# A change to a kernel

A Trainium2 kernel in raw Bass. Each change is traced through the code before it is run; then its result is given, and at the end why.

## The inputs

From the reference program:

~~~python
kernel_name = 'mk_seq_preln_d1_jaxref_r4_3ba65b'
~~~

The reference program's inputs, by name, type and shape:

~~~text
L0_attn_x: float32 [32, 512, 256]
L0_attn_Wq: float32 [256, 256]
L0_attn_bq: float32 [256]
L0_attn_Wk: float32 [256, 256]
L0_attn_bk: float32 [256]
L0_attn_Wv: float32 [256, 256]
L0_attn_bv: float32 [256]
L0_attn_Wo: float32 [256, 256]
L0_attn_bo: float32 [256]
L0_attn_W1: float32 [256, 1024]
L0_attn_b1: float32 [1024]
L0_attn_W2: float32 [1024, 256]
L0_attn_b2: float32 [256]
L0_attn_ln1_w: float32 [256]
L0_attn_ln1_b: float32 [256]
L0_attn_ln2_w: float32 [256]
L0_attn_ln2_b: float32 [256]
L0_ffn_tile_sigs: float32 [8, 32]
L0_ffn_W: float32 [8, 256, 256]
L0_ffn_b: float32 [8, 256]
~~~

## The kernel

This version passes the check below. Parts that the changes do not touch are left out, as marked.

~~~python
from contextlib import ExitStack
import math
import numpy as np
import concourse.bass as bass
from concourse import mybir
F32 = mybir.dt.float32
F32R = mybir.dt.float32r
I32 = mybir.dt.int32
U32 = mybir.dt.uint32
ALU = mybir.AluOpType
ACT = mybir.ActivationFunctionType
AX_X = mybir.AxisListType.X
P = 128
NB, L, D = 32, 512, 256
NT = L // P
KD = D // P
NH, HD = 16, 16
NPAIR = NH // 2
DFF = 1024
NM = DFF // P
NE, DPOS = 8, 32
# ... lines 22 to 25 left out
LOWEST = float(np.finfo(np.float32).min)
VW = HD + 1
MAX_AT = 6
SCORES_AT = ((0, 0), (0, 1), (0, 2), (0, 3), (1, 0))
# ... lines 30 to 43 stand in the diff
MAX_ROW = 3 * HD
def shape_constants():
    r = np.arange(P)
    parts = {}
    parts["ident"] = np.eye(P)
    q, k = r[:, None], r[None, :]
    parts["mask"] = np.concatenate([np.where(k >= q, 0.0, MASKED), np.where(k <= q, 0.0, MASKED)], 1)
    for name, stack, part in (("sel_qh", Q_STACK, "hi"), ("sel_ql", Q_STACK, "lo"),
# ... lines 52 to 59 left out
        parts[name] = m.reshape(P, -1)
    kcol = np.zeros((P, 1))
    for par in range(2):
        kcol[64 * par + MAX_ROW:64 * par + MAX_ROW + 2] = -1.0
    parts["minus_one_rows"] = kcol
# ... lines 65 to 73 stand in the diff
    div = np.exp((np.arange(0, DPOS, 2, dtype=np.float32) *
                  np.float32(-math.log(10000.0) / DPOS)).astype(np.float64)).astype(np.float32)
    ang = pos * div
    code = np.zeros((L, DPOS), np.float32)
    code[:, 0::2], code[:, 1::2] = np.sin(ang), np.cos(ang)
    codeT = np.zeros((P, L))
    codeT[:DPOS] = code.T
    parts["position_code"] = codeT
    at, cols = {}, 0
    for name, a in parts.items():
        at[name] = (cols, cols + a.shape[1])
        cols += a.shape[1]
    return np.ascontiguousarray(np.concatenate(list(parts.values()), 1).astype(np.float32)), at
def build(nc, x, Wq, bq, Wk, bk, Wv, bv, Wo, bo, W1, b1, W2, b2, ln1_w, ln1_b, ln2_w, ln2_b,
          sigs, We, be, consts, at, scratch, out):
    ctx = ExitStack()
    with ctx:
        def sb(name, shape, dt=F32):
            return ctx.enter_context(nc.sbuf_tensor(name, shape, dt))
        def sem(name):
            return ctx.enter_context(nc.semaphore(name))
        score_bank = [ctx.enter_context(nc.psum_tensor(f"score_bank{i}", [P, 512], F32)) for i in range(4)]
        ffn_bank = [ctx.enter_context(nc.psum_tensor(f"ffn_bank{i}", [P, 512], F32)) for i in range(2)]
        mix_bank = [ctx.enter_context(nc.psum_tensor(f"mix_bank{i}", [P, 512], F32)) for i in range(2)]
        input_bank = score_bank[0:2]
        select_bank = [score_bank[0:2] + ffn_bank, ffn_bank + score_bank[2:4]]
        ident = sb("ident", [P, P])
# ... lines 101 to 109 left out
        w2 = sb("w2", [P, NM, D])
# ... lines 111 to 116 left out
        x_in = sb("x_in", [P, NT, D])
# ... lines 118 to 123 left out
        nT_h = sb("nT_h", [P, KD, L], F32R)
        nT_l = sb("nT_l", [P, KD, L], F32R)
        qk_h = sb("qk_h", [P, 2, L], F32R)
        qk_l = sb("qk_l", [P, 2, L], F32R)
        q_pad = sb("q_pad", [P, NPAIR, 2, L], F32R)
        k_stack = sb("k_stack", [P, NPAIR, L], F32R)
        v_ones = sb("v_ones", [P, NT, NH * VW + HD])
        probs = sb("probs", [P, 4, 7 * 2 * P])
        ctxT = sb("ctxT", [P, 4, L])
        cn_h = sb("cn_h", [P, KD, L], F32R)
        cn_l = sb("cn_l", [P, KD, L], F32R)
# ... lines 135 to 143 left out
        mv2 = sb("mv2", [P, NT, 2])
        var1 = sb("var1", [P, 2, NT])
        scale1 = sb("scale1", [P, 2, NT])
        minus_mean1 = sb("minus_mean1", [P, NT])
# ... lines 148 to 161 stand in the diff
        wqkv_raw = staged[:, 0:KD * 3 * D].rearrange("p (k n) -> p k n", k=KD)
        wo_raw = staged[:, 1536:1536 + KD * D].rearrange("p (k n) -> p k n", k=KD)
        w1_raw = staged[:, 2048:2048 + KD * DFF].rearrange("p (k n) -> p k n", k=KD)
        route = staged[:, 4096:4096 + 1024]
        ncst = consts.shape[1]
        cst = stage2[:, 0:ncst]
        assert ncst <= NM * L
        def const(name):
            return cst[:, at[name][0]:at[name][1]]
        LEAD = 1
        loaded = sem("loaded")
        dve_step = sem("dve_step")
        pool_step = sem("pool_step")
        setup_mm = sem("setup_mm")
        setup_dve = sem("setup_dve")
        ready = sem("ready")
        PER = {}
        def counted(name, n):
            s = sem(name)
            PER[id(s)] = n
            return s
        x_loaded = counted("x_loaded", 16)
        x_used = counted("x_used", 1)
# ... lines 185 to 210 left out
        ctxq_ready = counted("ctxq_ready", NT)
# ... lines 212 to 222 left out
        n2Tl_done = counted("n2Tl_done", KD)
        up_ready = counted("up_ready", NM)
# ... lines 225 to 231 stand in the diff
        bn1_step = counted("bn1_step", NT)
        maxhi_step = counted("maxhi_step", 4)
# ... lines 234 to 237 left out
        sign_done = sem("sign_done")
        def until(eng, s, b, k):
            eng.wait_ge(s, b * PER[id(s)] + k)
        passed = {"DVE": sem("passed_by_dve"), "Pool": sem("passed_by_pool")}
        def apart(eng, name):
# ... lines 243 to 254 stand in the diff
        p2_rstd = sem("p2_rstd")
# ... lines 256 to 283 stand in the diff
                                     .rearrange("p (c e) -> p c e", e=NE) for i in (0, 32, 64))
        r_small = route[:, at_small + 96:at_small + 108].rearrange("p (a c) -> p a c", c=NT)
# ... lines 286 to 293 stand in the diff
        def col(v, n):
# ... lines 295 to 302 stand in the diff
            sp.dma_start(x_in[:, :, :], x_rows[0]).then_inc(x_loaded, 16)
            sp.dma_start(cst, consts).then_inc(loaded, 16)
            sp.dma_start(wqkv_raw[:, :, 0:D], Wq.rearrange("(k p) n -> p k n", p=P)).then_inc(loaded, 16)
            sp.dma_start(wqkv_raw[:, :, D:2 * D], Wk.rearrange("(k p) n -> p k n", p=P)).then_inc(loaded, 16)
            sp.dma_start(wqkv_raw[:, :, 2 * D:], Wv.rearrange("(k p) n -> p k n", p=P)).then_inc(loaded, 16)
            sp.dma_start(wo_raw, Wo.rearrange("(k p) n -> p k n", p=P)).then_inc(loaded, 16)
            sp.dma_start(w1_raw, W1.rearrange("(k p) n -> p k n", p=P)).then_inc(loaded, 16)
            sp.dma_start(w2[:, :, :], W2.rearrange("(k p) n -> p k n", p=P)).then_inc(loaded, 16)
            sp.dma_start(qkv_bias[:, 0:2], col(bq, 2), allow_slow_non_contiguous=True).then_inc(loaded, 16)
            sp.dma_start(qkv_bias[:, 2:4], col(bk, 2), allow_slow_non_contiguous=True).then_inc(loaded, 16)
            sp.dma_start(qkv_bias[:, 4:6], col(bv, 2), allow_slow_non_contiguous=True).then_inc(loaded, 16)
            sp.dma_start(b1_col[:, :], col(b1, NM), allow_slow_non_contiguous=True).then_inc(loaded, 16)
            for i, v in enumerate((ln1_w, ln1_b, ln2_w, ln2_b)):
                sp.dma_start(ln_col[:, i, :], col(v, KD), allow_slow_non_contiguous=True).then_inc(loaded, 16)
            for row, v in ((bo_row, bo), (b2_row, b2)):
                sp.dma_start(row[:, :], v.partition_broadcast(P)).then_inc(loaded, 16)
            sp.dma_start(route[0:DPOS, 0:NE], sigs.rearrange("t p -> p t"), allow_slow_non_contiguous=True).then_inc(loaded, 16)
            sp.dma_start(ident[:, :], consts[:, at["ident"][0]:at["ident"][1]]).then_inc(loaded, 16)
            def attention(b, ahead):
                if ahead:
                    until(sp, x_used, b, 1)
                    sp.dma_start(x_in[:, :, :], x_rows[b + 1]).then_inc(x_loaded, 16)
                for half in range(2):
                    until(sp, maxT_done, b, half + 1)
                    for par in range(2):
                        for part in range(2):
                            row = 64 * par + MAX_ROW + part
                            src = 8 * par + 4 * part
                            sp.dma_start(
                                q_pad[row:row + 1, 4 * half:4 * half + 4, par, :].bitcast(F32),
# ... lines 333 to 341 stand in the diff
            with sp.Fori(1, NB - 1) as b:
                attention(b, True)
                finish(b - 1)
# ... lines 345 to 355 stand in the diff
            nc.gpsimd.memset(minus_half[:, :, :], -0.5).then_inc(pool_step, 1)
            nc.gpsimd.memset(eps_col[:, :], EPS).then_inc(pool_step, 1)
            nc.gpsimd.memset(all_ones[:, :].bitcast(F32), 1.0).then_inc(pool_step, 1)
            nc.gpsimd.memset(q_pad[:, :, :, :].bitcast(F32), 0.0).then_inc(pool_step, 1)
            pool.wait_ge(pool_step, 1)
            nc.gpsimd.memset(v_ones[:, :, 0:NH * VW].rearrange("p t (h w) -> p t h w", w=VW)[:, :, :, 0:1],
# ... lines 362 to 381 left out
            def norm2(c):
# ... lines 383 to 388 left out
                for t in range(NT):
                    nc.gpsimd.tensor_scalar(normed[:, t, :], x2[:, t, :], minus_mean2[:, t:t + 1], scale2[:, t:t + 1],
                                            ALU.add, ALU.mult).then_inc(n2_ready, 1)
            def residual2(c):
                until(pool, n2_ready, c, NT)
                apart(pool, "Pool")
                nc.gpsimd.tensor_tensor(x2[:, :, :], x2[:, :, :], x_b2[:, :, :], ALU.add).then_inc(residual_ready, 1)
            def residuals(b):
# ... lines 397 to 399 left out
                for t in range(NT):
                    nc.gpsimd.tensor_tensor(x_b2[:, t, :], x_in[:, t, :], b2_row[:, :], ALU.add)
                for t in range(NT):
                    last = nc.gpsimd.tensor_scalar(x1[:, t, :], x_in[:, t, :], minus_mean1[:, t:t + 1],
                                                   scale1[:, 0, t:t + 1], ALU.add, ALU.mult)
                last.then_inc(x_used, 1)
                until(pool, x_used, b, 1)
                apart(pool, "Pool")
# ... lines 408 to 413 stand in the diff
                    apart(pool, "Pool")
                    blocks = probs[:, p % 4, 0:12 * P].rearrange("p (a h q) -> p a h q", h=2, q=P)
                    same, after = blocks[:, :, 0, :], blocks[:, :, 1, :]
                    last = probs[:, p % 4, 12 * P:14 * P].rearrange("p (a q) -> p a q", q=P)
                    for part, n, sign in ((same, 6, 1), (last, 2, 1), (after, 6, -1)):
                        done = nc.gpsimd.affine_select(
                            out=part, in_=part, compare_op=ALU.is_ge, fill=0.0,
# ... lines 421 to 429 left out
            with pool.Fori(1, NB - 1) as b:
                norm2(b - 1)
# ... lines 432 to 475 stand in the diff
            nc.scalar.activation(route[0:DPOS, 8:16], route[0:DPOS, 0:NE], ACT.Sign).then_inc(sign_done, 1)
            act.wait_ge(ready, 2)
            def round_banks(c, ready_sem, banks, dst, done_sem):
                for k in range(KD):
                    until(act, ready_sem, c, k + 1)
                    nc.scalar.activation(dst[:, k, :], banks[k][:, :], ACT.Copy).then_inc(done_sem, 1)
            def qk_hi(b, g):
                for i in range(2):
                    until(act, qk_ready, b, 2 * g + i + 1)
                    nc.scalar.activation(qk_h[:, i, :], ffn_bank[i][:, :], ACT.Identity,
                                         bias=qkv_bias[:, 2 * i + g:2 * i + g + 1]).then_inc(qkh_done, 1)
            def values(b):
                for u in range(2):
                    until(act, v_ready, b, u + 1)
                    dst = v_ones[:, 2 * u:2 * u + 2, 0:NH * VW].rearrange("p t (h w) -> p t h w", w=VW)[:, :, :, 1:VW]
                    nc.scalar.activation(dst, ffn_bank[u][:, :].rearrange("p (t h d) -> p t h d", t=2, d=HD),
                                         ACT.Copy).then_inc(v_done, 1)
            def stacks_out(b, pairs):
                for p in pairs:
# ... lines 495 to 497 left out
                    nc.scalar.activation(q_pad[64:P, p, 1, :], bank[64:P, :], ACT.Copy).then_inc(qsel_done, 1)
                    if p in ACT_K:
                        until(act, sel_ready, b, 2 * p + 2)
                        nc.scalar.activation(k_stack[:, p, :], select_bank[p // 4][(2 * p + 1) % 4][:, :], ACT.Identity,
                                             bias=minus_one_rows[:, 0:1]).then_inc(ksel_by_act, 1)
            def gelu(c, m):
                until(act, up_ready, c, m + 1)
                nc.scalar.activation(hidden[:, m, :], ffn_bank[m % 2][:, :], ACT.Gelu_apprx_tanh,
                                     bias=b1_col[:, m:m + 1]).then_inc(gelu_done, 1)
            def max_out(b, half):
# ... lines 508 to 510 left out
                nc.scalar.activation(maxT[:, :], mix_bank[half][0:16, :], ACT.Copy).then_inc(maxT_done, 1)
            def exps(b, p):
                for kc in range(NT):
                    until(act, sT_ready, b, NT * p + kc + 1)
                    if kc == 0 and p >= 4 and p % 2 == 0:
                        until(act, ctx_ready, b, p // 2 - 1)
# ... lines 517 to 527 stand in the diff
                    values(b)
# ... lines 529 to 535 stand in the diff
                if c is not None:
                    round_banks(c, n2T_ready, mix_bank, cn_h, n2Th_done)
# ... lines 538 to 549 left out
                if ahead:
                    round_banks(b + 1, nT_ready, input_bank, nT_h, nTh_done)
            round_banks(0, nT_ready, input_bank, nT_h, nTh_done)
            iteration(0, None, True)
            with act.Fori(1, NB - 1) as b:
# ... lines 555 to 582 stand in the diff
            def link(ins):
                steps[0] += 1
                ins.then_inc(dve_step, 1)
                dve.wait_ge(dve_step, steps[0])
            def stats(b):
                until(dve, x_loaded, b, 16)
                for t in range(NT):
                    nc.vector.bn_stats(stats1[:, t, :], x_in[:, t, :]).then_inc(bn1_step, 1)
# ... lines 591 to 629 left out
            nc.vector.tensor_tensor(r_onehot, r_cand, spread(r_small[:, 1, :]), ALU.is_equal).then_inc(setup_dve, 1)
# ... lines 631 to 638 left out
            for e in range(NE - 1):
                link(nc.vector.tensor_tensor(r_start[:, e + 1:e + 2], r_start[:, e:e + 1], r_groups[:, e:e + 1],
                                             ALU.add))
            link(nc.vector.memset(r_gexp, 0.0))
            for e in range(1, NE):
                link(nc.vector.scalar_tensor_tensor(r_gexp, const("unit_iota"), r_start[:, e:e + 1], r_gexp,
                                                    ALU.is_ge, ALU.add))
            nc.vector.tensor_copy(unit_expert[:, :], r_gexp)
            link(nc.vector.tensor_scalar(r_start, r_start, float(SLOTS), None, ALU.mult))
# ... lines 648 to 653 stand in the diff
            link(nc.vector.tensor_copy(r_small[:, 1, :], r_int[:, NT:2 * NT]))
            link(nc.vector.scalar_tensor_tensor(r_small[:, 2, :], r_small[:, 1, :], -float(SLOTS), r_small[:, 0, :],
                                                ALU.mult, ALU.add))
            for c in range(NT):
                nc.vector.tensor_scalar(r_row[:, c, :], const("slot_of_row"), r_small[:, 2, c:c + 1], None,
                                        ALU.is_equal)
                last = nc.vector.tensor_scalar(r_group[:, c, :], const("unit_iota"), r_small[:, 1, c:c + 1],
                                               const("position_plus_1")[:, c:c + 1], ALU.is_equal, ALU.mult)
# ... lines 662 to 673 stand in the diff
                until(dve, hi_done, c, k + 1)
                nc.vector.tensor_tensor(lo[:, k, :], banks[k][:, :], hi[:, k, :].bitcast(F32), ALU.subtract)\
                    .then_inc(lo_done, 1)
            def rest_of_banks(c, banks, hi, hi_done, lo, lo_done):
                for k in range(KD):
                    rest_of_bank(c, k, banks, hi, hi_done, lo, lo_done)
            def normalise(c):
                for t in range(NT):
                    until(dve, ctxq_ready, c, t + 1)
                    heads = score_bank[t][:, :].rearrange("p (h w) -> p h w", w=32)
                    nc.vector.reciprocal(inv_sum[:, t, :].unsqueeze(2), heads[:, :, 0:1]).then_inc(inv_step, 1)
# ... lines 685 to 706 left out
            def aggregate2(c):
# ... lines 708 to 714 left out
                nc.vector.tensor_scalar(var2[:, :], mv2[:, :, 1], EPS, None, ALU.add).then_inc(mv2_ready, 1)
            def k_stack_of(b, p):
# ... lines 717 to 719 left out
                nc.vector.tensor_scalar(k_stack[:, p, :], select_bank[p // 4][(2 * p + 1) % 4][:, :],
                                        minus_one_rows[:, 0:1], None, ALU.add).then_inc(ksel_done, 1)
            def head_max(b, h):
                until(dve, s_ready, b, h + 1)
                apart(dve, "DVE")
                for t in range(NT):
                    bank = score_bank[2 * (h % 2) + t // 2]
                    c0 = 2 * P * (t % 2)
                    lo = P if t == 0 else 0
                    block_ = bank[:, c0 + lo:c0 + 2 * P]
                    last = nc.vector.tensor_tensor_reduce(
                        out=block_, in0=block_, in1=mask[:, lo:2 * P],
                        scale=1.0, scalar=LOWEST, op0=ALU.add, op1=ALU.max, accum_out=row_max[:, t, h:h + 1])
                last.then_inc(max_done, 1)
            def max_split(b, half):
# ... lines 735 to 738 left out
                for par in range(2):
                    until(dve, maxhi_step, b, 2 * half + par + 1)
                    hi = max_hi[:, :, half, par, :].bitcast(F32)
# ... lines 742 to 745 left out
            def outputs(c, u):
                if u == 0:
                    until(dve, residual_ready, c, 1)
                    dve.wait_ge(y_free, LEAD + c)
                until(dve, down_ready, c, u + 1)
                nc.vector.tensor_tensor(y[:, 2 * u:2 * u + 2, :].rearrange("p t d -> p (t d)"),
                                        ffn_bank[u][:, :],
                                        x2[:, 2 * u:2 * u + 2, :].rearrange("p t d -> p (t d)"), ALU.add)\
                    .then_inc(y_done, 1)
# ... lines 755 to 775 stand in the diff
                    qk_lo(b, 0, 1)
                if c is not None:
                    normalise(c)
                if c is not None:
                    rest_of_banks(c, mix_bank, cn_h, cTh_done, cn_l, cTl_done)
# ... lines 781 to 788 left out
                    after_attention(c, 1)
                    aggregate2(c)
# ... lines 791 to 797 stand in the diff
                    qk_lo(b, 1, 1)
                    head_max(b, 1)
# ... lines 800 to 822 left out
                if b is not None:
                    save_ctx(b, 2)
                    if ahead:
                        rest_of_banks(b + 1, input_bank, nT_h, nTh_done, nT_l, nTl_done)
                    save_ctx(b, 3)
            rest_of_banks(0, input_bank, nT_h, nTh_done, nT_l, nTl_done)
            iteration(0, None, True)
            with dve.Fori(1, NB - 1) as b:
# ... lines 831 to 841 stand in the diff
                    dve.wait_ge(p2_bn, m * RUN + (j + 1))
                    apart(dve, "DVE")
# ... lines 844 to 866 stand in the diff
                    nc.vector.tensor_tensor(
                        rows_out[i % 2][:, 2 * u:2 * u + 2, :].rearrange("p t d -> p (t d)"),
# ... lines 869 to 890 stand in the diff
            pe.wait_ge(loaded, 16 * NLOAD)
            for m in range(6):
                for k in range(KD):
                    mm(score_bank[0][:, m:m + 1], wqkv_raw[:, k, P * m:P * m + P], ln_col[:, 1, k:k + 1],
# ... lines 895 to 922 left out
            def split_product(out, pairs):
                terms = [(a[0], a[2]) for a in pairs] + [(a[1], a[2]) for a in pairs] + [(a[0], a[3]) for a in pairs]
# ... lines 925 to 938 left out
            def context_to_rows(c):
                until(pe, ctx_saved, c, 4)
                for t in range(NT):
# ... lines 942 to 944 left out
                    last.then_inc(ctxq_ready, 1)
# ... lines 946 to 1003 left out
            def scores(b, h, c):
# ... lines 1005 to 1013 left out
                for t in range(NT):
                    bank = score_bank[2 * (h % 2) + t // 2]
                    c0 = 2 * P * (t % 2)
                    lo = P if t == 0 else 0
# ... lines 1018 to 1068 left out
            def context(b, g):
# ... lines 1070 to 1074 left out
                for kc in range(NT):
                    n = 2 * P if kc < NT - 1 else P
                    for j in range(4):
                        slot = 2 * (g % 2) + j // 2
                        r0 = 4 * P * kc + n * (j % 2)
                        last = mm(mix_bank[g % 2][32 * j:32 * j + 32, P * kc:P * kc + n],
                                  v_ones[:, kc, VW * (4 * g + j):VW * (4 * g + j) + 32],
                                  probs[:, slot, r0:r0 + n], start=kc == 0, stop=kc == NT - 1,
# ... lines 1083 to 1089 stand in the diff
                    if e >= 4:
                        pe.wait_ge(p2_weights, e - 3)
# ... lines 1092 to 1098 stand in the diff
                    project_qk(b, 0)
                if c is not None:
                    context_to_rows(c)
# ... lines 1102 to 1156 left out
            with pe.Fori(1, NB - 1) as b:
                iteration(b, b - 1, True)
            iteration(NB - 1, NB - 2, False)
# ... lines 1160 to 1188 stand in the diff
        "L0_ffn_tile_sigs", "L0_ffn_W", "L0_ffn_b"]
def kernel(**inputs):
# ... lines 1191 to 1194 left out
    for name in _INS:
        a = np.ascontiguousarray(inputs[name])
        arrays[f"in_{name}"] = a
        args.append(nc.dram_tensor(f"in_{name}", a.shape, mybir.dt.from_np(a.dtype), kind="ExternalInput").ap())
# ... lines 1199 to 1205 stand in the diff
    return r.results[0]["out_rows"].reshape(NB, L, D)
~~~

## The check

Each version is built for the chip and then run in the instruction-level simulator with its race detector on. The run must end, and the outputs must be finite and agree with the reference within bounds. A version can fail by a data race, a semaphore race, a deadlock, NaN or inf, wrong values, a read of memory that it has not written, or a refusal by the build. The simulator fills memory that was never written with NaN and refuses most reads of bytes that still belong to an earlier tile.

## Change 1, to the kernel above

~~~diff
--- before.py
+++ after.py
@@ -30,14 +30,13 @@
 STATS_AT = 5
 DOWN_AT = (0, 0, 1, 2, 2, 4, 6, 7)
 ACT_K = (4,)
-SLOTS = 16
-QUADS = P // SLOTS
-RUN = NB // QUADS
-assert RUN == NT
+SLOTS = 4
+RUN = 4
 DEPTH = 8
-AHEAD = 4
-NUNIT = -(-((L + NE * (SLOTS - 1)) // SLOTS) // DEPTH) * DEPTH
-NCOL = NUNIT + 2 * DEPTH
+NUNIT = -(-(-(-(L + NE * (SLOTS - 1)) // SLOTS)) // RUN)
+NCOL = (NUNIT + DEPTH) * RUN
+TAIL = NUNIT % DEPTH
+assert SLOTS * NB == P
 EMPTY = float(1 << 20)
 Q_STACK = ("hi", "lo", "hi")
 K_STACK = ("hi", "hi", "lo")
@@ -65,9 +64,8 @@
     parts["before"] = (q < k).astype(np.float32)
     parts["ones"] = np.ones((P, P))
     parts["unit_iota"] = np.broadcast_to(np.arange(NCOL), (P, NCOL))
-    parts["slot_of_row"] = np.broadcast_to(r // QUADS, (P, P))
-    parts["first_run"] = (r % QUADS - QUADS)[:, None]
-    parts["first_row"] = (L * RUN * (r % QUADS))[:, None] + L * np.arange(RUN)[None, :] - 1
+    parts["slot_of_row"] = np.broadcast_to(r // NB, (P, P))
+    parts["first_row"] = (L * (r % NB) - 1)[:, None]
     parts["position_plus_1"] = r[:, None] + P * np.arange(NT)[None, :] + 1
     parts["expert_rank"] = np.broadcast_to(NE - np.arange(NE), (P, NT, NE)).reshape(P, -1)
     pos = np.arange(L, dtype=np.float32)[:, None]
@@ -148,14 +146,14 @@
         minus_mean2 = sb("minus_mean2", [P, NT])
         var2 = sb("var2", [P, NT])
         scale2 = sb("scale2", [P, NT])
-        row_index = sb("row_index", [P, NCOL, 1 + RUN], I32)
-        gather_rows = sb("gather_rows", [P, DEPTH], I32)
+        row_index = sb("row_index", [P, NCOL], I32)
         scatter_rows = sb("scatter_rows", [P, 2, RUN], I32)
+        y_rows = sb("y_rows", [P, NT], I32)
         unit_expert = sb("unit_expert", [P, NCOL], I32)
-        unit_scale = sb("unit_scale", [P, 2, NT])
-        unit_std = sb("unit_std", [P, 2, NT])
+        unit_scale = sb("unit_scale", [P, RUN, NT])
+        unit_std = sb("unit_std", [P, RUN, NT])
         eps_col = sb("eps_col", [P, 1])
-        unit_shift = sb("unit_shift", [P, 2, NT])
+        unit_shift = sb("unit_shift", [P, RUN, NT])
         assert NH * VW + HD >= (NH - 1) * VW + 32
         staged = probs[:, :, :].rearrange("p a b -> p (a b)")
         stage2 = hidden[:, :, :].rearrange("p a b -> p (a b)")
@@ -225,7 +223,8 @@
         gelu_done = counted("gelu_done", NM)
         down_ready = counted("down_ready", 2)
         y_done = counted("y_done", 2)
-        y_stored = counted("y_stored", 16)
+        y_stored = counted("y_stored", 16 * NT)
+        y_rows_step = counted("y_rows_step", 1)
         y_free = sem("y_free")
         inv_step = counted("inv_step", NT)
         bn2_step = counted("bn2_step", NT)
@@ -243,12 +242,11 @@
             eng.sem_inc(passed[name], 1)
         p2_zeroed = sem("p2_zeroed")
         p2_raw = sem("p2_raw")
+        p2_bias_raw = sem("p2_bias_raw")
         p2_tr = sem("p2_tr")
-        p2_hi = sem("p2_hi")
         p2_bias = sem("p2_bias")
         p2_weights = sem("p2_weights")
-        p2_gather_rows = sem("p2_gather_rows")
-        p2_gather = [sem(f"p2_gather{i}") for i in range(DEPTH)]
+        p2_load = [sem(f"p2_load{i}") for i in range(DEPTH)]
         p2_bn = sem("p2_bn")
         p2_mv = sem("p2_mv")
         p2_std = sem("p2_std")
@@ -256,28 +254,39 @@
         p2_scale = sem("p2_scale")
         p2_norm = sem("p2_norm")
         p2_nT = sem("p2_nT")
-        p2_nTh = sem("p2_nTh")
-        p2_nTl = sem("p2_nTl")
+        p2_copied = sem("p2_copied")
         p2_y = sem("p2_y")
         p2_scatter_rows = sem("p2_scatter_rows")
         p2_out = sem("p2_out")
+        P2_LEAD = 4
         p2_scatter = [sem(f"p2_scatter{i}") for i in range(2)]
         HL = NE * KD * D
-        we_raw = staged[:, 0:HL].rearrange("p (e o d) -> p e o d", e=NE, o=KD)
-        pads = q_pad[:, :, :, :].rearrange("p a b c -> p (a b c)")
-        we_h = pads[:, 0:HL].rearrange("p (e k o) -> p e k o", e=NE, k=KD)
-        we_l = pads[:, HL:2 * HL].rearrange("p (e k o) -> p e k o", e=NE, k=KD)
+        def pair_of_experts(v):
+            return v.rearrange("p (e o d) -> p e o d", e=2, o=KD)
+        we_raw = [pair_of_experts(v) for v in (
+            v_ones[:, :, :].rearrange("p a b -> p (a b)")[:, 0:2 * KD * D],
+            staged[:, HL + NE * D:HL + NE * D + 2 * KD * D],
+            x_in[:, :, :].rearrange("p t d -> p (t d)"),
+            ctxT[:, :, :].rearrange("p a b -> p (a b)")[:, 0:2 * KD * D])]
+        we_T = staged[:, 0:HL]
+        we_of = we_T.rearrange("p (e k o) -> p e k o", e=NE, k=KD)
         bias_parts = k_stack[:, :, :].rearrange("p a b -> p (a b)")[:, 0:NE * D]
         bias_of = bias_parts.rearrange("p (e o) -> p e o", e=NE)
         bias_raw = staged[:, HL:HL + NE * D]
         BIAS_LO = 32
         all_ones = sb("all_ones", [P, P], F32R)
-        rows_in = [(stage2, staged)[i // AHEAD][:, RUN * D * (i % AHEAD):RUN * D * (i % AHEAD + 1)]
-                   .rearrange("p (j d) -> p j d", j=RUN) for i in range(DEPTH)]
+        unit_cols = RUN * D
+        spare = ctxT[:, :, :].rearrange("p a b -> p (a b)")
+        rows_in = [v.rearrange("p (j d) -> p j d", j=RUN) for v in
+                   [stage2[:, unit_cols * i:unit_cols * (i + 1)] for i in range(4)] +
+                   [spare[:, 0:unit_cols], spare[:, unit_cols:2 * unit_cols],
+                    x_in[:, :, :].rearrange("p t d -> p (t d)"), staged[:, HL + NE * D:HL + NE * D + unit_cols]]]
+        assert len(rows_in) == DEPTH
         rows_out = [y, x2]
         unit_normed = [normed, x1]
         p2_banks = [ffn_bank, score_bank[0:2]]
-        p2_T = [(nT_h, nT_l), (cn_h, cn_l)]
+        p2_T = [w2[:, 4 * i:4 * i + 4, :].rearrange("p m d -> p (m d)").rearrange("p (k c) -> p k c", k=KD)
+                for i in range(2)]
         b_wide = route[:, 16:16 + KD * P].rearrange("p (k n) -> p k n", k=KD)
         at_small = 16 + KD * P
         r_score, r_cand, r_onehot = (route[:, at_small + i:at_small + i + NT * NE]
@@ -286,8 +295,8 @@
         r_groups = route[:, at_small + 108:at_small + 116]
         r_start = route[:, at_small + 116:at_small + 124]
         r_gexp = route[:, at_small + 124:at_small + 124 + NCOL]
-        r_tmp = route[:, at_small + 272:at_small + 272 + NCOL]
-        assert NCOL <= 128
+        r_tmp = route[:, at_small + 300:at_small + 300 + NCOL]
+        assert 124 + NCOL <= 300 and at_small + 300 + NCOL <= 1024
         r_int = sb("r_int", [P, 8], I32)
         r_row = staged[:, 5120:5120 + NT * P].rearrange("p (c n) -> p c n", c=NT)
         r_group = staged[:, 5632:5632 + NT * NCOL].rearrange("p (c n) -> p c n", c=NT)
@@ -295,8 +304,8 @@
             return v.rearrange("(m p) -> p m", p=P)
         NLOAD = 19
         x_rows = x.rearrange("b (t p) d -> b p t d", p=P)
-        y_rows = scratch.rearrange("(t p) (b d) -> b p t d", t=NT, b=NB)
-        scratch_runs = scratch.rearrange("l (q r) -> (l q) r", q=QUADS)
+        scratch_rows = scratch.rearrange("a (b d) -> (a b) d", b=NB)
+        unit_rows = scratch.rearrange("(m j a) (b d) -> m (a b) j d", j=RUN, a=SLOTS, b=NB)
         block = ctx.enter_context(nc.Block())
         @block.sync
         def _(sp):
@@ -333,9 +342,7 @@
                                 maxT[src:src + 4, :],
                             ).then_inc(max_rows[half], 16)
             def finish(c):
-                until(sp, y_done, c, 2)
-                sp.dma_start(y_rows[c], y[:, :, :]).then_inc(y_stored, 16)
-                until(sp, y_stored, c, 16)
+                until(sp, y_stored, c, 16 * NT)
                 sp.sem_inc(y_free, 1)
             sp.sem_inc(y_free, LEAD)
             attention(0, True)
@@ -345,11 +352,30 @@
             attention(NB - 1, False)
             finish(NB - 2)
             until(sp, ctx_ready, NB - 1, 4)
-            sp.dma_start(staged[:, 0:HL].rearrange("p (e o d) -> p e o d", e=NE, o=KD),
-                         We.rearrange("e (o p) d -> p e o d", p=P)).then_inc(p2_raw, 16)
+            until(sp, x_used, NB - 1, 1)
+            for i in range(3):
+                sp.dma_start(we_raw[i], We[2 * i:2 * i + 2].rearrange("e (o p) d -> p e o d", p=P))\
+                    .then_inc(p2_raw, 16)
             for part in (0, BIAS_LO):
-                sp.dma_start(bias_raw[part:part + 1, :], be.rearrange("(a e) o -> a (e o)", a=1)).then_inc(p2_raw, 16)
+                sp.dma_start(bias_raw[part:part + 1, :], be.rearrange("(a e) o -> a (e o)", a=1))\
+                    .then_inc(p2_bias_raw, 16)
+            until(sp, ctxq_ready, NB - 1, NT)
+            sp.dma_start(we_raw[3], We[6:8].rearrange("e (o p) d -> p e o d", p=P)).then_inc(p2_raw, 16)
             finish(NB - 1)
+            sp.wait_ge(p2_tr, NE)
+            def load_unit(m, i):
+                sp.dma_start(rows_in[i], unit_rows[m]).then_inc(p2_load[i], 16)
+            for m in range(DEPTH):
+                load_unit(m, m)
+            with sp.Fori(DEPTH, NUNIT - TAIL, DEPTH) as n0:
+                for i in range(DEPTH):
+                    sp.wait_ge(p2_out, 2 * n0 + (2 * (i - DEPTH) + P2_LEAD + 2))
+                    load_unit(n0 + i, i)
+            for i in range(TAIL):
+                sp.wait_ge(p2_out, 2 * (NUNIT - TAIL + i - DEPTH) + P2_LEAD + 2)
+                load_unit(NUNIT - TAIL + i, i)
+            for i in range(DEPTH):
+                sp.wait_ge(p2_load[i], 16 * (NUNIT // DEPTH + (1 if i < TAIL else 0)))
         @block.gpsimd
         def _(pool):
             nc.gpsimd.memset(v_ones[:, :, :], 0.0).then_inc(pool_step, 1)
@@ -408,6 +434,19 @@
                 for t in range(NT):
                     last = nc.gpsimd.tensor_tensor(x1[:, t, :], x1[:, t, :], bo_row[:, :], ALU.add)
                 last.then_inc(x1_ready, 1)
+            def next_rows(c):
+                pool.wait_ge(y_free, LEAD + c)
+                apart(pool, "Pool")
+                nc.gpsimd.tensor_scalar(y_rows[:, :], y_rows[:, :], 1.0, None, ALU.add).then_inc(y_rows_step, 1)
+            def store(c):
+                until(pool, y_rows_step, c, 1)
+                apart(pool, "Pool")
+                until(pool, y_done, c, 2)
+                apart(pool, "Pool")
+                for t in range(NT):
+                    nc.gpsimd.indirect_dma_start(
+                        scratch_rows, bass.IndirectOffsetOnAxis(ap=y_rows[:, t:t + 1].bitcast(U32), axis=0),
+                        y[:, t, :], None, bounds_check=NUNIT * RUN * SLOTS * NB - 1, oob_is_err=False).then_inc(y_stored, 16)
             def masks(b):
                 for p in range(NPAIR):
                     until(pool, exp_done, b, NT * (p + 1))
@@ -432,44 +471,37 @@
                 residual2(b - 1)
                 residuals(b)
                 norm1(b + 1)
+                next_rows(b - 1)
                 masks(b)
+                store(b - 1)
             norm2(NB - 2)
             residual2(NB - 2)
             residuals(NB - 1)
+            next_rows(NB - 2)
             masks(NB - 1)
+            store(NB - 2)
             nc.gpsimd.memset(bias_parts.bitcast(F32), 0.0).then_inc(p2_zeroed, 1)
             norm2(NB - 1)
             residual2(NB - 1)
-            def gather(m, i):
-                pool.wait_ge(p2_gather_rows, m + 1)
-                apart(pool, "Pool")
-                nc.gpsimd.indirect_dma_start(
-                    rows_in[i].rearrange("p j d -> p (j d)"), None, scratch_runs,
-                    bass.IndirectOffsetOnAxis(ap=gather_rows[:, i:i + 1].bitcast(U32), axis=0),
-                    bounds_check=L * QUADS - 1, oob_is_err=False).then_inc(p2_gather[i], 16)
+            next_rows(NB - 1)
+            store(NB - 1)
             def scatter(n, i):
                 pool.wait_ge(p2_scatter_rows, n + 1)
                 apart(pool, "Pool")
-                pool.wait_ge(p2_out, 2 * n + 2)
+                pool.wait_ge(p2_out, 2 * n + (P2_LEAD + 2))
                 apart(pool, "Pool")
                 for j in range(RUN):
                     nc.gpsimd.indirect_dma_start(
                         out, bass.IndirectOffsetOnAxis(ap=scatter_rows[:, i % 2, j:j + 1].bitcast(U32), axis=0),
                         rows_out[i % 2][:, j, :], None,
                         bounds_check=NB * L - 1, oob_is_err=False).then_inc(p2_scatter[i % 2], 16)
-            until(pool, y_stored, NB - 1, 16)
-            for m in range(AHEAD):
-                gather(m, m)
-            pool.wait_ge(p2_tr, NE)
-            apart(pool, "Pool")
-            with pool.Fori(0, NUNIT, DEPTH) as n0:
+            with pool.Fori(0, NUNIT - TAIL, DEPTH) as n0:
                 for i in range(DEPTH):
-                    gather(n0 + (i + AHEAD), (i + AHEAD) % DEPTH)
                     scatter(n0 + i, i)
+            for i in range(TAIL):
+                scatter(NUNIT - TAIL + i, i)
             for i in range(2):
                 pool.wait_ge(p2_scatter[i], 16 * RUN * (NUNIT // 2))
-            for i in range(DEPTH):
-                pool.wait_ge(p2_gather[i], 16 * (NUNIT // DEPTH + (1 if i < AHEAD else 0)))
         @block.scalar
         def _(act):
             act.wait_ge(loaded, 16 * NLOAD)
@@ -517,11 +549,11 @@
                     n = 4 * P if kc < NT - 1 else 2 * P
                     nc.scalar.activation(probs[:, p % 4, 4 * P * kc:4 * P * kc + n], score_bank[kc][:, 0:n],
                                          ACT.Exp, scale=SCALE).then_inc(exp_done, 1)
-            def weights_hi():
+            def weights_out():
                 for i in range(NE):
                     act.wait_ge(p2_tr, i + 1)
-                    dst = we_h.rearrange("p e k o -> p (e k o)")[:, 512 * i:512 * i + 512]
-                    nc.scalar.activation(dst, score_bank[i % 4][:, :], ACT.Copy).then_inc(p2_hi, 1)
+                    nc.scalar.activation(we_T[:, KD * D * i:KD * D * i + KD * D], score_bank[i % 4][:, :], ACT.Copy)\
+                        .then_inc(p2_weights, 1)
             def iteration(b, c, ahead):
                 if b is not None:
                     qk_hi(b, 0)
@@ -529,7 +561,7 @@
                 if c is not None:
                     round_banks(c, cT_ready, mix_bank, cn_h, cTh_done)
                 if b is None:
-                    weights_hi()
+                    weights_out()
                 if b is not None:
                     stacks_out(b, range(0, 4))
                     qk_hi(b, 1)
@@ -555,28 +587,42 @@
                 iteration(b, b - 1, True)
             iteration(NB - 1, NB - 2, False)
             iteration(None, NB - 1, False)
+            def unit_sqrt(m, i):
+                act.wait_ge(p2_mv, m + 1)
+                nc.scalar.activation(unit_std[:, i % RUN, :], mv2[:, :, 1], ACT.Sqrt, bias=eps_col[:, :])\
+                    .then_inc(p2_std, 1)
             def unit_norm(m, i):
-                act.wait_ge(p2_mv, m + 1)
-                nc.scalar.activation(unit_std[:, i % 2, :], mv2[:, :, 1], ACT.Sqrt, bias=eps_col[:, :])\
-                    .then_inc(p2_std, 1)
                 act.wait_ge(p2_scale, m + 1)
                 if not (isinstance(m, int) and m < 2):
                     act.wait_ge(p2_nT, (m - 1) * KD)
                 for j in range(RUN):
                     last = nc.scalar.activation(unit_normed[i % 2][:, j, :], rows_in[i % DEPTH][:, j, :], ACT.Identity,
-                                                bias=unit_shift[:, i % 2, j:j + 1], scale=unit_scale[:, i % 2, j:j + 1])
+                                                bias=unit_shift[:, i % RUN, j:j + 1],
+                                                scale=unit_scale[:, i % RUN, j:j + 1])
                 last.then_inc(p2_norm, 1)
-            def unit_hi(m, i):
+            def unit_copy(m, i):
                 for k in range(KD):
                     act.wait_ge(p2_nT, m * KD + (k + 1))
-                    nc.scalar.activation(p2_T[i % 2][0][:, k, :], mix_bank[k][:, :], ACT.Copy).then_inc(p2_nTh, 1)
+                    nc.scalar.activation(p2_T[i % 2][:, k, :], mix_bank[k][:, :], ACT.Copy)\
+                        .then_inc(p2_copied, 1)
+            def unit_act(n, i, left):
+                if left > 1:
+                    unit_copy(n + 1, i + 1)
+                if left > 3:
+                    unit_sqrt(n + 3, i + 3)
+                if left > 2:
+                    unit_norm(n + 2, i + 2)
+            unit_sqrt(0, 0)
+            unit_sqrt(1, 1)
             unit_norm(0, 0)
+            unit_sqrt(2, 2)
             unit_norm(1, 1)
-            unit_hi(0, 0)
-            with act.Fori(0, NUNIT, DEPTH) as n0:
+            unit_copy(0, 0)
+            with act.Fori(0, NUNIT - TAIL - DEPTH, DEPTH) as n0:
                 for i in range(DEPTH):
-                    unit_hi(n0 + (i + 1), i + 1)
-                    unit_norm(n0 + (i + 2), i + 2)
+                    unit_act(n0 + i, i, DEPTH)
+            for n in range(NUNIT - TAIL - DEPTH, NUNIT):
+                unit_act(n, n % DEPTH, NUNIT - n)
         @block.vector
         def _(dve):
             steps = [0]
@@ -648,6 +694,7 @@
             link(nc.vector.tensor_tensor(r_score, r_score, r_start.unsqueeze(1).broadcast_to([P, NT, NE]), ALU.add))
             link(nc.vector.tensor_tensor(r_score, r_score, r_onehot, ALU.mult))
             link(nc.vector.tensor_reduce(r_small[:, 0, :], r_score, AX_X, ALU.add))
+            nc.vector.tensor_scalar(y_rows[:, :], r_small[:, 0, :], float(NB), -1.0, ALU.mult, ALU.add)
             link(nc.vector.tensor_copy(r_int[:, 0:NT], r_small[:, 0, :]))
             link(nc.vector.tensor_scalar(r_int[:, NT:2 * NT], r_int[:, 0:NT], SLOTS.bit_length() - 1, None,
                                          ALU.arith_shift_right))
@@ -662,12 +709,8 @@
             last.then_inc(setup_dve, 1)
             dve.wait_ge(setup_mm, 4)
             nc.vector.tensor_scalar(r_gexp, score_bank[2][:, 0:NCOL], 0.0, EMPTY, ALU.is_equal, ALU.mult)
-            link(nc.vector.tensor_scalar(r_tmp, score_bank[2][:, 0:NCOL], float(QUADS), const("first_run"),
-                                         ALU.mult, ALU.add))
-            link(nc.vector.tensor_tensor(row_index[:, :, 0], r_gexp, r_tmp, ALU.add))
-            for j in range(RUN):
-                link(nc.vector.scalar_tensor_tensor(row_index[:, :, 1 + j], score_bank[2][:, 0:NCOL],
-                                                    const("first_row")[:, j:j + 1], r_gexp, ALU.add, ALU.add))
+            link(nc.vector.tensor_scalar(r_tmp, score_bank[2][:, 0:NCOL], const("first_row"), None, ALU.add))
+            link(nc.vector.tensor_tensor(row_index[:, :], r_gexp, r_tmp, ALU.add))
             nc.vector.memset(max_parts[:, :, :, :, :, :], 0.0).then_inc(ready, 1)
             dve.wait_ge(ready, 2)
             def rest_of_bank(c, k, banks, hi, hi_done, lo, lo_done):
@@ -755,21 +798,15 @@
             def save_ctx(b, g):
                 until(dve, ctx_ready, b, g + 1)
                 nc.vector.tensor_copy(ctxT[:, g, :], mix_bank[g % 2][:, :]).then_inc(ctx_saved, 1)
-            def weights_lo():
-                dve.wait_ge(p2_raw, 48)
+            def bias_rows():
+                dve.wait_ge(p2_bias_raw, 32)
                 dve.wait_ge(p2_zeroed, 1)
                 for part in (0, BIAS_LO):
                     nc.vector.tensor_copy(bias_parts[part:part + 1, :], bias_raw[part:part + 1, :]).then_inc(p2_bias, 1)
                 dve.wait_ge(p2_bias, 2)
                 lo_row = slice(BIAS_LO, BIAS_LO + 1)
                 nc.vector.tensor_tensor(bias_parts[lo_row, :], bias_raw[lo_row, :], bias_parts[lo_row, :].bitcast(F32),
-                                        ALU.subtract)
-                for i in range(NE):
-                    dve.wait_ge(p2_hi, i + 1)
-                    part = slice(KD * D * i, KD * D * i + KD * D)
-                    nc.vector.tensor_tensor(we_l.rearrange("p e k o -> p (e k o)")[:, part], score_bank[i % 4][:, :],
-                                            we_h.rearrange("p e k o -> p (e k o)")[:, part].bitcast(F32),
-                                            ALU.subtract).then_inc(p2_weights, 1)
+                                        ALU.subtract).then_inc(p2_weights, 1)
             def iteration(b, c, ahead):
                 if b is not None:
                     qk_lo(b, 0, 0)
@@ -791,7 +828,7 @@
                 if b is not None:
                     k_stack_of(b, 3)
                 else:
-                    weights_lo()
+                    bias_rows()
                 if b is not None:
                     head_max(b, 0)
                     qk_lo(b, 1, 0)
@@ -831,11 +868,8 @@
                 iteration(b, b - 1, True)
             iteration(NB - 1, NB - 2, False)
             iteration(None, NB - 1, False)
-            def gather_table(m, i):
-                nc.vector.tensor_copy(gather_rows[:, i % DEPTH:i % DEPTH + 1], row_index[:, bass.ds(m, 1), 0])\
-                    .then_inc(p2_gather_rows, 1)
             def row_stats(m, i, n0):
-                dve.wait_ge(p2_gather[i % DEPTH], n0 * (16 // DEPTH) + 16 * (i // DEPTH + 1))
+                dve.wait_ge(p2_load[i % DEPTH], n0 * (16 // DEPTH) + 16 * (i // DEPTH + 1))
                 for j in range(RUN):
                     nc.vector.bn_stats(stats2[:, j, :], rows_in[i % DEPTH][:, j, :]).then_inc(p2_bn, 1)
                 for j in range(RUN):
@@ -844,23 +878,18 @@
                     last = nc.vector.bn_aggr(mv2[:, j, :], stats2[:, j, :])
                 last.then_inc(p2_mv, 1)
             def scale_shift(m, i):
-                if not (isinstance(m, int) and m < 2):
-                    dve.wait_ge(p2_norm, m - 1)
+                if not (isinstance(m, int) and m < RUN):
+                    dve.wait_ge(p2_norm, m - (RUN - 1))
                 dve.wait_ge(p2_std, m + 1)
-                scale, shift = unit_scale[:, i % 2, :], unit_shift[:, i % 2, :]
-                nc.vector.reciprocal(scale, unit_std[:, i % 2, :]).then_inc(p2_rstd, 1)
+                scale, shift = unit_scale[:, i % RUN, :], unit_shift[:, i % RUN, :]
+                nc.vector.reciprocal(scale, unit_std[:, i % RUN, :]).then_inc(p2_rstd, 1)
                 dve.wait_ge(p2_rstd, m + 1)
                 nc.vector.scalar_tensor_tensor(shift, mv2[:, :, 0], -1.0, scale, ALU.mult, ALU.mult)\
                     .then_inc(p2_scale, 1)
-            def unit_lo(m, i):
-                for k in range(KD):
-                    dve.wait_ge(p2_nTh, m * KD + (k + 1))
-                    nc.vector.tensor_tensor(p2_T[i % 2][1][:, k, :], mix_bank[k][:, :],
-                                            p2_T[i % 2][0][:, k, :].bitcast(F32), ALU.subtract).then_inc(p2_nTl, 1)
             def unit_out(n, i, n0):
                 if not (isinstance(n, int) and n < 2):
                     dve.wait_ge(p2_scatter[i % 2], n0 * (16 * RUN // 2) + 16 * RUN * (i // 2))
-                nc.vector.tensor_copy(scatter_rows[:, i % 2, :], row_index[:, bass.ds(n, 1), 1:1 + RUN])\
+                nc.vector.tensor_copy(scatter_rows[:, i % 2, :], row_index[:, bass.ds(n * RUN, RUN)])\
                     .then_inc(p2_scatter_rows, 1)
                 for u in range(2):
                     dve.wait_ge(p2_y, 2 * n + (u + 1))
@@ -869,22 +898,22 @@
                         p2_banks[i % 2][u][:, :],
                         rows_in[i % DEPTH][:, 2 * u:2 * u + 2, :].rearrange("p t d -> p (t d)"), ALU.add)\
                         .then_inc(p2_out, 1)
-            def units(n0):
-                for i in range(DEPTH):
-                    gather_table(n0 + (i + AHEAD), i + AHEAD)
-                    row_stats(n0 + (i + 2), i + 2, n0)
-                    unit_lo(n0 + (i + 1), i + 1)
-                    scale_shift(n0 + (i + 2), i + 2)
+            def units(n0, left):
+                for i in range(min(DEPTH, left)):
+                    if left - i > 3:
+                        row_stats(n0 + (i + 3), i + 3, n0)
                     unit_out(n0 + i, i, n0)
-            for m in range(AHEAD):
-                gather_table(m, m)
-            for m in range(2):
+                    if left - i > 3:
+                        scale_shift(n0 + (i + 3), i + 3)
+            dve.sem_inc(p2_out, P2_LEAD)
+            for m in range(3):
                 row_stats(m, m, 0)
                 scale_shift(m, m)
-            unit_lo(0, 0)
-            units(0)
-            with dve.Fori(DEPTH, NUNIT, DEPTH) as n0:
-                units(n0)
+            units(0, NUNIT)
+            with dve.Fori(DEPTH, NUNIT - TAIL - DEPTH, DEPTH) as n0:
+                units(n0, NUNIT)
+            units(NUNIT - TAIL - DEPTH, TAIL + DEPTH)
+            units(NUNIT - TAIL, TAIL)
         @block.tensor
         def _(pe):
             mm = nc.tensor.matmul
@@ -1083,7 +1112,7 @@
                                   skip_group_check=True)
                 last.then_inc(ctx_ready, 1)
             def weights():
-                pe.wait_ge(p2_raw, 48)
+                pe.wait_ge(p2_raw, 16 * 4)
                 for e in range(NE):
                     if e == 2:
                         until(pe, x2_done, NB - 1, 2)
@@ -1092,7 +1121,7 @@
                     for k in range(KD):
                         for o in range(KD):
                             last = nc.tensor.transpose(score_bank[e % 4][:, D * k + P * o:D * k + P * o + P],
-                                                       we_raw[:, e, o, P * k:P * k + P], ident[:, :])
+                                                       we_raw[e // 2][:, e % 2, o, P * k:P * k + P], ident[:, :])
                     last.then_inc(p2_tr, 1)
             def iteration(b, c, ahead):
                 if b is not None:
@@ -1160,29 +1189,33 @@
             iteration(None, NB - 1, False)
             def unit_transposes(m, i):
                 if not (isinstance(m, int) and m == 0):
-                    pe.wait_ge(p2_nTl, m * KD)
+                    pe.wait_ge(p2_copied, m * KD)
                 pe.wait_ge(p2_norm, m + 1)
                 transpose_rows(unit_normed[i % 2], mix_bank, p2_nT)
             def unit_products(n, i):
-                pe.wait_ge(p2_nTl, n * KD + KD)
-                hi, lo = p2_T[i % 2]
-                e = pe.value_load(unit_expert[0:1, bass.ds(n, 1)], min_val=0, max_val=NE - 1)
+                pe.wait_ge(p2_copied, n * KD + KD)
+                pe.wait_ge(p2_out, 2 * n + (P2_LEAD - 2))
+                nT = p2_T[i % 2]
                 for j in range(RUN):
+                    e = pe.value_load(unit_expert[0:1, bass.ds(n * RUN + j, 1)], min_val=0, max_val=NE - 1)
                     dst = p2_banks[i % 2][j // 2][:, D * (j % 2):D * (j % 2) + D]
-                    c = slice(P * j, P * j + P)
-                    terms = [(a[:, k, c], w[:, bass.ds(e, 1), k, :]) for a, w in ((hi, we_h), (lo, we_h), (hi, we_l))
-                             for k in range(KD)]
-                    terms.append((all_ones[:, :], bias_of[:, bass.ds(e, 1), :]))
-                    for t, (lhsT, rhs) in enumerate(terms):
-                        last = mm(dst, lhsT, rhs, start=t == 0, stop=t == len(terms) - 1)
+                    mm(dst, all_ones[:, :], bias_of[:, bass.ds(e, 1), :], start=True, stop=False)
+                    for k in range(KD):
+                        last = mm(dst, nT[:, k, P * j:P * j + P], we_of[:, bass.ds(e, 1), k, :],
+                                  start=False, stop=k == KD - 1)
                     if j % 2:
                         last.then_inc(p2_y, 1)
-            pe.wait_ge(p2_weights, NE)
+            pe.wait_ge(p2_weights, NE + 1)
             unit_transposes(0, 0)
-            with pe.Fori(0, NUNIT, DEPTH) as n0:
+            with pe.Fori(0, NUNIT - TAIL, DEPTH) as n0:
                 for i in range(DEPTH):
                     unit_transposes(n0 + (i + 1), i + 1)
                     unit_products(n0 + i, i)
+            for i in range(TAIL):
+                n = NUNIT - TAIL + i
+                if n + 1 < NUNIT:
+                    unit_transposes(n + 1, i + 1)
+                unit_products(n, i)
 _INS = ["L0_attn_x", "L0_attn_Wq", "L0_attn_bq", "L0_attn_Wk", "L0_attn_bk", "L0_attn_Wv", "L0_attn_bv",
         "L0_attn_Wo", "L0_attn_bo", "L0_attn_W1", "L0_attn_b1", "L0_attn_W2", "L0_attn_b2",
         "L0_attn_ln1_w", "L0_attn_ln1_b", "L0_attn_ln2_w", "L0_attn_ln2_b",
@@ -1199,7 +1232,7 @@
     consts, at = shape_constants()
     arrays["shape_constants"] = consts
     cst = nc.dram_tensor("shape_constants", consts.shape, F32, kind="ExternalInput").ap()
-    scratch = nc.dram_tensor("attended", (L, NB * D), F32, kind="Internal").ap()
+    scratch = nc.dram_tensor("attended", (NCOL * SLOTS, NB * D), F32, kind="Internal").ap()
     out = nc.dram_tensor("out_rows", (NB * L, D), F32, kind="ExternalOutput").ap()
     build(nc, *args, cst, at, scratch, out)
     r = run_bass_kernel_spmd(nc, [arrays], core_ids=[0])
~~~

### Trace

1. The hunks in order:
- Constants: `SLOTS = 4`, `RUN = 4`, new `NUNIT`, `NCOL`, `TAIL`.
- Shape constants: `slot_of_row` and `first_row` are redefined; `first_run` goes.
- Tensors: `row_index` flattened, `gather_rows` removed, `y_rows` added, unit statistics four deep.
- Semaphores: `y_stored` counts 16*NT; `y_rows_step`, `p2_bias_raw`, `p2_load[8]`, `p2_copied` added; `p2_hi`, `p2_nTh`, `p2_nTl`, gathers removed.
- Views: `we_raw` in four pieces, `we_T` in `staged`, `rows_in` in hidden, ctxT, x_in and staged, `p2_T` in w2.
- SP: `finish` only waits and increments `y_free`, SP loads weights and units. Pool: `next_rows`, `store`, scatters with a tail. ACT: `weights_out`, `unit_sqrt/norm/copy`. DVE: `bias_rows`, new unit order. PE: bias first, fp32 products, one expert per `j`.
- DRAM: `scratch` becomes NCOL*SLOTS rows.

2. Constants. L + 8*3 = 536; 536/4 = 134; 134/4 rounds up to NUNIT = 34. NCOL = 42*4 = 168, TAIL = 2, scratch has 672 rows. `r_gexp` ends at 124+168 = 292, at most 300. `r_tmp` ends at 272+300+168 = 740. `r_group` ends at 5632+672 = 6304 of 7168. The printed tensors grow by 80 bytes: row_index -448, gather_rows -32, unit_expert +448, y_rows +16, statistics +96. Space is no concern.

3. Does `store` address the right rows? `y_rows` starts at pos*32 - 1 and gains 1 per batch, so batch c goes to pos*32 + c. `unit_rows` puts slot a and batch b on partition 32a+b, which agrees with `r // NB` and `r % NB`. Values stay below 17408, exact in fp32. `next_rows(c)` waits `y_free >= 1 + c`, which needs finish(c-1) and so all 64 of `y_stored` for c-1. Neither the index column nor the count is shared by two batches in flight.

4. Could moving the store to Pool deadlock? At b, Pool's `next_rows(b-1)` needs finish(b-2), which SP runs before attention(b). `store(b-1)` follows `masks(b)`, which needs attention(b), and SP issues that before finish(b-1). The chain moves forward.

5. Buffers of the weight load. `we_raw[0]` takes v_ones after `ctx_ready(31, 4)`; `we_raw[1]` is staged 6144:7168, disjoint from bias_raw 4096:6144; x_in waits `x_used`; ctxT waits `ctxq_ready`. `p2_raw` totals 64 and PE waits `16 * 4`. The bias pieces have their own semaphore, 32. These are closed.

6. Drain of the transposed weights. PE writes `score_bank[e % 4]` for e = 0..7 and increments `p2_tr`. From e = 4 a bank is reused, guarded by the unchanged lines `if e >= 4: pe.wait_ge(p2_weights, e - 3)`. Before the change DVE alone incremented `p2_weights`, once per bank read in `weights_lo`, so value 1 meant that bank 0 was drained.

7. Who increments `p2_weights` now? ACT in `weights_out`: `.then_inc(p2_weights, 1)` after each of 8 copies. DVE in `bias_rows`: the final subtraction also ends in `.then_inc(p2_weights, 1)`. The total is 9, matching `pe.wait_ge(p2_weights, NE + 1)` before the units. The intermediate waits were not raised.

8. Is the DVE increment ordered against ACT's? `bias_rows` waits `p2_bias_raw >= 32`, `p2_zeroed >= 1` and its own `p2_bias`. None of these follows an ACT copy of a weight bank. ACT waits only `p2_tr` i+1, and nothing printed makes it wait for the bias subtraction. So at e = 4 the wait for 1 can be met by ACT's copy of bank 0 or by DVE's bias row.

9. With numbers: the bias DMAs are issued before SP even waits for `ctxq_ready`, while `p2_raw` reaches 64 only after the fourth weight load. DVE can deliver its 1 before ACT copies anything. Then the wait at e = 4 (needs 1) passes with bank 0 unread, e = 5 (needs 2) passes after ACT's first copy only, and so on, always one bank short. PE could overwrite `score_bank[0]` while ACT reads it; the Trainium skill's PSUM page says that such same-bank access by two engines is a collision, not arbitrated. If DVE is late the values come out right, yet the wait is still ambiguous. Could an order come through `x2_done` at e = 2? That wait concerns DVE's residual add of batch 31, which reads `score_bank[2]` and `score_bank[3]`; it does not hold the bias increment behind ACT's first drain, nor make PE see that drain.

10. Unit pipeline. `P2_LEAD = 4`: `unit_products(n)` waits 2n+2, which means n-1 units are out, so unit n-2 has freed its bank. The load of unit 8 waits 6, so unit 0 is out. DVE statistics cover 0..2, 3..10, 11..18, 19..26, 27..33. ACT covers n = 0..23 in the loop, then 24..33. At n, DVE's `scale_shift(n+3)` needs `unit_sqrt(n+3)`, which follows `unit_copy(n+1)`, which needs PE's transposes of n+1, issued before the products of n. No cycle. `mv2` is overwritten only after `p2_std` of the previous unit was waited for.

11. Is `p2_T` in w2 safe? Copy m follows transposes m, which PE issues after products m-2. The final scatter wait is 16*4*17 for each of the two semaphores, matching 34 units.

12. Does every loaded row have a writer? `store` writes 512 distinct positions, while units 0..33 load 544 scratch rows. At least 32 padding rows are never written by any printed line. The old gather skipped empty slots by the EMPTY index; the plain `load_unit` does not. Those rows would still hold the simulator's NaN fill when `load_unit` reads them. That is a second fault, but `load_unit` runs only after `sp.wait_ge(p2_tr, NE)`, so after all eight weight transposes.

13. Ranking. The ambiguous `p2_weights` wait at e = 4 comes first in the program: two engines, no order between their increments, and a threshold of 1 that either meets. Its consequence would be a PSUM race on `score_bank[0]`, but the ambiguity lies in the wait itself on every schedule. The unwritten scratch rows come later. The forecast is a semaphore race on `p2_weights`.

Verdict before the run: it fails with a semaphore race (chance of passing: 4 in 100).

### Result

The version failed with a semaphore race.

~~~text
SemaphoreRace: DVE (I-2563) increments semaphore 171:p2_weights from 2 to 3 and is not ordered after PE (I-5167)'s wait for it >= 1, which can be met by Activation (I-1356) (incremented it to 1) and also by this update: on hardware the wait may pass after either.
~~~

## Trying a fix

Steps 7 to 9: the message's wait for >= 1 is PE's `e - 3` at `e == 4`; Activation's 0 to 1 is meant, DVE's 2 to 3 is not. `p2_bias` gets a third count. Step 12's unwritten rows, independent of it, receive finite `x_in` before `y_free` opens.

~~~diff
--- before.py
+++ after.py
@@ -227,4 +227,5 @@
         y_rows_step = counted("y_rows_step", 1)
         y_free = sem("y_free")
+        scratch_filled = sem("scratch_filled")
         inv_step = counted("inv_step", NT)
         bn2_step = counted("bn2_step", NT)
@@ -345,4 +346,8 @@
                 until(sp, y_stored, c, 16 * NT)
                 sp.sem_inc(y_free, 1)
+            until(sp, x_loaded, 0, 16)
+            for m in range(NUNIT):
+                sp.dma_start(unit_rows[m], x_in[:, :, :]).then_inc(scratch_filled, 16)
+            sp.wait_ge(scratch_filled, 16 * NUNIT)
             sp.sem_inc(y_free, LEAD)
             attention(0, True)
@@ -807,5 +812,5 @@
                 lo_row = slice(BIAS_LO, BIAS_LO + 1)
                 nc.vector.tensor_tensor(bias_parts[lo_row, :], bias_raw[lo_row, :], bias_parts[lo_row, :].bitcast(F32),
-                                        ALU.subtract).then_inc(p2_weights, 1)
+                                        ALU.subtract).then_inc(p2_bias, 1)
             def iteration(b, c, ahead):
                 if b is not None:
@@ -1206,5 +1211,6 @@
                     if j % 2:
                         last.then_inc(p2_y, 1)
-            pe.wait_ge(p2_weights, NE + 1)
+            pe.wait_ge(p2_weights, NE)
+            pe.wait_ge(p2_bias, 3)
             unit_transposes(0, 0)
             with pe.Fori(0, NUNIT - TAIL, DEPTH) as n0:
~~~

Only ACT now counts `p2_weights`, so `e - 3` means drained banks. DVE's third `p2_bias` follows its own wait for 2, and PE needs 3 before the units. The 34 fills total 544 and finish before SP reloads `x_in` and before Pool's first store, which follows `next_rows` and `y_free`. One semaphore is added. The unit pipeline has not yet been reached by a run; a further fault there is the main risk. Chance of passing: 72 in 100.

The patched version passed the check.

The run confirms that both mends together pass; neither ran alone, so that the unwritten rows would have failed is unproven. The patched version was not run on a chip. The race is cured: only ACT now counts `p2_weights`, and PE separately waits for the bias. The fill covers all 544 scratch rows that the units load, most of which are stored over later. Given up: on SP, attention(0) and the reload of `x_in` wait behind 34 fills.

## Why change 1 failed

A threshold that means "this bank is drained" holds only while no increment that the wait does not count can meet it in the drain's place. Such an increment is safe if it is ordered after the wait, or after the increments that the wait counts. DVE's was ordered after neither. In the earlier kernel DVE alone incremented `p2_weights`, once per bank, which kept the count exact.

The fault is real on a chip. If DVE comes early, PE may write a score bank that ACT has yet to drain. The Trainium skill's PSUM page says a TensorE write and a ScalarE access to one bank and quadrant at once are not arbitrated: an error is raised, and a colliding read mostly returns wrong data. Even in the run's order, the wait for 3 at e = 6 could be met with only two banks copied. No run shows this.

The trace in hindsight. The forecast was right. Steps 7 and 8 decided it: 8 + 1 = 9 increments, with the intermediate waits left at e - 3.

Step 9's order, DVE before any ACT copy, is not run: in the failing run the count stood at 2 before DVE added to it. What it says of `x2_done` rests on left-out lines, and step 8 could not see DVE's whole order; the message settles that nothing orders the DVE increment after PE's wait.

Step 12's second fault recounts: 34*4*4 = 544 rows loaded per batch, 512 written, 32 unwritten. No run shows it alone. The patched version does not have it: its fills write all 544 rows of every batch, and the first store follows the wait on `scratch_filled` through `y_free`.

To carry over. When a change makes a second engine increment a semaphore, check every intermediate wait on it, not just the final total: a threshold that stands for certain increments holds only if no other increment can meet it in their place, as where every other increment is ordered after the wait or after those increments.
